# A change to a kernel

A Trainium2 kernel in raw Bass for eight cores. Each change is traced through the code before it is run; then its result is given, and at the end why.

## The inputs

From the reference program:

~~~python
kernel_name = 'mk_macaron_d2_jaxref_r8_dd94d2'
~~~

The reference program's inputs, by name, type and shape, before any split over the cores:

~~~text
L0_attn_x_bld: float32 [16, 512, 128]
L0_attn_Wq: float32 [128, 16, 64]
L0_attn_Wkv_down: float32 [128, 32]
L0_attn_Wk_up: float32 [32, 16, 64]
L0_attn_Wv_up: float32 [32, 16, 64]
L0_attn_Wout: float32 [16, 64, 128]
L0_ffn_gate_w: float32 [128, 8]
L0_ffn_gate_b: float32 [8]
L0_ffn_expert_w: float32 [8, 128, 128]
L0_ffn_expert_b: float32 [8, 128]
L1_attn_w_qkv: float32 [128, 3072]
L1_attn_w_out: float32 [1024, 128]
L1_attn_b_out: float32 [128]
L1_attn_w_th: float32 [16, 16]
L1_ffn_prototypes: float32 [32, 128]
L1_ffn_B: float32 [32, 16, 128]
L1_ffn_A: float32 [32, 128, 16]
L1_ffn_bias: float32 [32, 128]
L1_ffn_temp: float32 []
~~~

## The kernel

This version passes the check below. Parts that the changes do not touch are left out, as marked.

~~~python
import concourse.bass as bass
from concourse import mybir
from contextlib import ExitStack
F32 = mybir.dt.float32
BF16 = mybir.dt.bfloat16
F32R = mybir.dt.float32r
ALU = mybir.AluOpType
ACT = mybir.ActivationFunctionType
AX = mybir.AxisListType
P = 128
CORES = 8
NB, L, D = 16 // CORES, 512, 128
NT = L // P
H, HD = 16, 64
HG = 4
NG = H // HG
NC = H // 2
NE = 8
LD = 32
NPROTO, RANK = 32, 16
NR = NPROTO * RANK
QW = 32
NW = L // QW
KW = 65
DL = P // H
EPS = 1e-5
GATE_MIN = 0.1
MASKED = -1e30
BIG = 1e30
def bc(ap, dim, n):
    shape = list(ap.shape)
    return ap.unsqueeze(dim).broadcast_to(shape[:dim] + [n] + shape[dim:])
class Signal:
    def __init__(self, nc, name, per=1):
        self.sem, self.per = nc.alloc_semaphore(name), per
    def at(self, use, k=None):
        return use * self.per + (self.per if k is None else k)
class Chain(Signal):
    def begin(self, use):
        self.count = use * self.per
    def step(self):
        self.count += 1
        return self.count
class Side:
    def __init__(self, stages):
        self.stages, self.plan = stages, []
        self.start([], 1)
    def start(self, plan, slots):
        assert not self.plan
        self.plan, self.length, self.slots, self.slot = list(plan), len(plan), slots, 0
    def run_to(self, left):
        while len(self.plan) > left:
            stage, use, b, t = self.plan.pop(0)
            self.stages[stage](use, b, t)
    def tick(self, n=1):
        self.slot += n
        self.run_to(max(0, self.length - self.length * self.slot // self.slots))
    def finish(self):
        self.run_to(0)
# ... lines 60 to 89 left out
    def pool_rstd(self, pool, u):
        nc, m = self.nc, self.m
        pool.wait_ge(self.stats_done.sem, self.stats_done.at(u))
        nc.gpsimd.tensor_tensor(self.var_eps[:, :], self.var[:, :], m.eps[:, :], ALU.add).then_inc(self.ve_done.sem, 1)
        pool.wait_ge(self.ve_done.sem, self.ve_done.at(u))
        nc.gpsimd.tensor_tensor(self.rstd[:, :], self.var_eps[:, :], m.neg_half[:, :], ALU.pow).then_inc(self.rstd_done.sem, 1)
# ... lines 96 to 105 left out
    def tensor(self, pe, u, bank):
        nc, m = self.nc, self.m
        pe.wait_ge(self.xn_done.sem, self.xn_done.at(u))
        for k in range(NT):
            last = nc.tensor.transpose(bank[:, k * P:(k + 1) * P], self.xn[:, k, :], m.ident[:, :])
        last.then_inc(self.turned.sem, 1)
    def scalar(self, act, u, bank, xnT):
        act.wait_ge(self.turned.sem, self.turned.at(u))
        self.nc.scalar.copy(xnT, bank[:, 0:L]).then_inc(self.out.sem, 1)
class Moe:
    TICKS = 21
    TILE_AT = (10, 14, 16, 18)
    def __init__(self, nc, sb, m):
        self.nc, self.m = nc, m
        self.norm = Norm(nc, sb, m, "moe")
        self.lg = sb("moe_logits", [P, NT, NE])
        self.ex = sb("moe_exp", [P, NT, NE])
        self.small = sb("moe_small", [P, 6, NT])
        self.w = sb("moe_w", [P, NT, 32])
# ... lines 125 to 137 left out
    def mixed(self, use, k):
        return self.mix.at(use, 4 * (k + 1) + (k > 0))
    def vector(self, dve):
# ... lines 141 to 151 left out
        def add_high(use, b, k):
            dve.wait_ge(mix.sem, self.mixed(use, k))
            dve.wait_ge(self.summed.sem, self.summed.at(use, k + 1))
            xk = m.x[:, b * NT + k, :]
            nc.vector.tensor_tensor(xk, xk, self.total[:, k % 2], ALU.add).then_inc(self.done.sem, 1)
        def tick(use, b, t):
# ... lines 158 to 167 left out
            elif t == 6:
                gate.begin(use)
                dve.wait_ge(self.logits.sem, self.logits.at(use))
                nc.vector.tensor_tensor(lg[:, :, :], m.side[1][:, 0:NT * NE].rearrange("p (k e) -> p k e", e=NE),
                                        bc(m.gate_b[:, :], 1, NT), ALU.add).then_inc(gate.sem, 1)
                dve.wait_ge(gate.sem, gate.step())
                nc.vector.tensor_reduce(small[:, 0, :], lg[:, :, :], AX.X, ALU.max).then_inc(gate.sem, 1)
                dve.wait_ge(gate.sem, gate.step())
                nc.vector.tensor_tensor(lg[:, :, :], lg[:, :, :], bc(small[:, 0, :], 2, NE), ALU.subtract).then_inc(self.centred.sem, 1)
            elif t == 8:
                dve.wait_ge(self.e_done.sem, self.e_done.at(use))
# ... lines 179 to 181 left out
                dve.wait_ge(gate.sem, gate.step())
                nc.vector.tensor_tensor(ex[:, :, :], ex[:, :, :], bc(small[:, 2, :], 2, NE), ALU.mult).then_inc(gate.sem, 1)
                dve.wait_ge(gate.sem, gate.step())
                nc.vector.scalar_tensor_tensor(lg[:, :, :], ex[:, :, :], GATE_MIN, ex[:, :, :],
# ... lines 186 to 193 left out
                dve.wait_ge(gate.sem, gate.step())
                nc.vector.scalar_tensor_tensor(w[:, :, 0:NE], lg[:, :, :], 0.5, bc(small[:, 5, :], 2, NE),
                                               ALU.mult, ALU.mult).then_inc(self.w_done.sem, 1)
                mix.begin(use)
                dve.wait_ge(self.w_done.sem, self.w_done.at(use))
            elif t == 12:
                dve.wait_ge(self.bias_ps.sem, self.bias_ps.at(use))
                dve.wait_ge(mix.sem, mix.count)
                xb = m.x[:, b * NT:(b + 1) * NT, :]
                nc.vector.tensor_tensor(xb, xb, m.side[0].rearrange("p (k o) -> p k o", o=D), ALU.add).then_inc(mix.sem, 1)
                mix.step()
            if t in self.TILE_AT:
                add_low(use, b, self.TILE_AT.index(t))
            if t in (14, 16, 18, 20):
                add_high(use, b, (t - 14) // 2)
        return tick
    def scalar(self, act):
        nc, m = self.nc, self.m
        def tick(use, b, t):
            if t == 4:
                self.norm.scalar(act, use, m.side[0], self.xnT[:, :])
            elif t == 7:
                act.wait_ge(self.centred.sem, self.centred.at(use))
                nc.scalar.activation(self.ex[:, :, :], self.lg[:, :, :], ACT.Exp).then_inc(self.e_done.sem, 1)
            elif t == 10:
                act.wait_ge(self.wt_ps.sem, self.wt_ps.at(use))
                nc.scalar.copy(self.wT[:, :], m.side[1][:, 0:P]).then_inc(self.wt_sb.sem, 1)
            elif t in (12, 14, 16, 18):
                k = (t - 12) // 2
                act.wait_ge(self.w_done.sem, self.w_done.at(use))
                act.wait_ge(self.y_high.sem, self.y_high.at(use, k + 1))
                if k >= 2:
                    act.wait_ge(self.summed.sem, self.summed.at(use, k - 1))
                for e in range(4, NE):
                    last = nc.scalar.activation(self.part[:, k % 2, e - 4], m.side[1][:, (e - 4) * D:(e - 3) * D],
                                                ACT.Copy, scale=self.w[:, k, e:e + 1])
                last.then_inc(self.parts.sem, 1)
        return tick
    def pool(self, pool):
        nc = self.nc
        def tick(use, b, t):
            if t == 1:
                self.norm.pool_rstd(pool, use)
            elif t in (13, 15, 17, 19):
                k = (t - 13) // 2
                q = k % 2
                pool.wait_ge(self.parts.sem, self.parts.at(use, k + 1))
                nc.gpsimd.tensor_tensor(self.sum2[:, q], self.part[:, q, 0:2], self.part[:, q, 2:4], ALU.add).then_inc(self.pairs.sem, 1)
                pool.wait_ge(self.pairs.sem, self.pairs.at(use, k + 1))
                if k >= 2:
                    pool.wait_ge(self.done.sem, self.done.at(use, k - 1))
                nc.gpsimd.tensor_tensor(self.total[:, q], self.sum2[:, q, 0], self.sum2[:, q, 1], ALU.add).then_inc(self.summed.sem, 1)
        return tick
    def tensor(self, pe):
        nc, m, norm = self.nc, self.m, self.norm
        def experts(k, half, signal):
            nc.tensor.matmul(m.side[half], self.xnT[:, k * P:(k + 1) * P], m.expert_w[:, half * L:(half + 1) * L],
                             start=True, stop=True).then_inc(signal.sem, 1)
        def tick(use, b, t):
            if t == 3:
                if use in m.side_free_for_moe:
                    pe.wait_ge(*m.side_free_for_moe[use])
                norm.tensor(pe, use, m.side[0])
            elif t == 5:
                pe.wait_ge(norm.out.sem, norm.out.at(use))
                for k in range(NT):
                    last = nc.tensor.matmul(m.side[1][:, k * NE:(k + 1) * NE], self.xnT[:, k * P:(k + 1) * P],
                                            m.gate_w[:, :], start=True, stop=True)
                last.then_inc(self.logits.sem, 1)
            elif t == 9:
                pe.wait_ge(self.w_done.sem, self.w_done.at(use))
                nc.tensor.transpose(m.side[1][:, 0:P], self.w[:, :, :].rearrange("p k e -> p (k e)"),
                                    m.ident[:, :]).then_inc(self.wt_ps.sem, 1)
                experts(0, 0, self.y_low)
            elif t == 11:
                pe.wait_ge(self.wt_sb.sem, self.wt_sb.at(use))
                experts(0, 1, self.y_high)
                pe.wait_ge(self.mix.sem, self.mixed(use, 0))
                nc.tensor.matmul(m.side[0], self.wT[:, :], m.expert_b[:, :, :].rearrange("p k o -> p (k o)"),
                                 start=True, stop=True).then_inc(self.bias_ps.sem, 1)
            elif t in (13, 15, 17):
                k = (t - 11) // 2
                pe.wait_ge(self.mix.sem, self.mixed(use, k - 1) + (k == 1))
                experts(k, 0, self.y_low)
                pe.wait_ge(self.parts.sem, self.parts.at(use, k))
                experts(k, 1, self.y_high)
        return tick
class Proto:
    TICKS = 25
    LAST = 2 * NB - 1
    def __init__(self, nc, sb, m):
        self.nc, self.m = nc, m
        self.norm = Norm(nc, sb, m, "proto")
        t = lambda name: sb("proto_" + name, [P, NT, NPROTO])
        self.squares_out = sb("proto_squares_out", [P, NT, D])
        self.x2 = sb("proto_x2", [P, NT])
        self.d2, self.eq, self.rest, self.key = t("d2"), t("eq"), t("rest"), t("key")
        self.first, self.second, self.w = t("first"), t("second"), t("w")
        self.dist = sb("proto_dist", [P, 2, NT])
        self.small = sb("proto_small", [P, 10, NT])
        self.wT = sb("proto_wT", [P, P])
        self.hw = sb("proto_hw", [P, 2, NPROTO, RANK])
        self.hwT = sb("proto_hwT", [P, NR // P, L])
        self.xnT = sb("proto_xnT", [P, L])
        s = lambda name, per=1: Signal(nc, "proto_" + name, per)
        self.cross, self.sq, self.pair_done, self.dist_done = s("cross_products"), s("xn_squares"), s("two_smallest"), s("distances")
        self.gap, self.e_done, self.w_done = s("distance_gap"), s("second_exp"), s("weights")
        self.wt_ps, self.wt_sb = s("weightsT"), s("weightsT_copied")
        self.h, self.hw_done, self.ht, self.ht_sb = s("down", NT), s("down_weighted", NT), s("downT", NT), s("downT_copied", NT)
        self.o, self.done = s("up"), s("x_added")
        self.near = Chain(nc, "proto_distance_steps", 3)
        self.top = Chain(nc, "proto_nearest_steps", 16)
    def down_bank(self, use, k):
        return self.m.main[k] if use == self.LAST else self.m.side[0]
    def turn_bank(self, use, k):
        return self.m.main[NT + k % 2] if use == self.LAST else self.m.side[1]
    def vector(self, dve):
        nc, m, norm = self.nc, self.m, self.norm
        d2, eq, key, first, second, small, top, near = self.d2, self.eq, self.key, self.first, self.second, self.small, self.top, self.near
        def smallest(value, onehot, at, done):
            v, kmax = small[:, at, :], small[:, at + 1, :]
            nc.vector.tensor_reduce(v, value, AX.X, ALU.min).then_inc(top.sem, 1)
            dve.wait_ge(top.sem, top.step())
            nc.vector.tensor_tensor(eq[:, :, :], value, bc(v, 2, NPROTO), ALU.is_equal).then_inc(top.sem, 1)
            dve.wait_ge(top.sem, top.step())
            nc.vector.tensor_tensor(key[:, :, :], eq[:, :, :], bc(m.rank_back[:, :], 1, NT), ALU.mult).then_inc(top.sem, 1)
            dve.wait_ge(top.sem, top.step())
            nc.vector.tensor_reduce(kmax, key[:, :, :], AX.X, ALU.max).then_inc(top.sem, 1)
            dve.wait_ge(top.sem, top.step())
            nc.vector.tensor_tensor(onehot, key[:, :, :], bc(kmax, 2, NPROTO), ALU.is_equal).then_inc(done.sem, 1)
        def weigh(use, k):
            dve.wait_ge(self.h.sem, self.h.at(use, k + 1))
            if k >= 2:
                dve.wait_ge(self.ht.sem, self.ht.at(use, k - 1))
            nc.vector.tensor_tensor(self.hw[:, k % 2], self.down_bank(use, k).rearrange("p (n r) -> p n r", r=RANK),
                                    bc(self.w[:, k, :], 2, RANK), ALU.mult).then_inc(self.hw_done.sem, 1)
        def tick(use, b, t):
            if t == 0:
                if use:
                    dve.wait_ge(self.done.sem, self.done.at(use - 1))
                dve.wait_ge(*m.x_for_proto[use])
                norm.vector_stats(dve, use, b)
            elif t == 2:
                norm.vector_apply(dve, use, b)
            elif t == 6:
                near.begin(use)
                dve.wait_ge(self.cross.sem, self.cross.at(use))
                nc.vector.scalar_tensor_tensor(d2[:, :, :], m.side[1][:, 0:P].rearrange("p (k n) -> p k n", n=NPROTO),
                                               -2.0, bc(m.proto_sq[:, :], 1, NT), ALU.mult, ALU.add).then_inc(near.sem, 1)
                dve.wait_ge(near.sem, near.step())
                dve.wait_ge(self.sq.sem, self.sq.at(use))
                nc.vector.tensor_tensor(d2[:, :, :], d2[:, :, :], bc(self.x2[:, :], 2, NPROTO), ALU.add).then_inc(near.sem, 1)
                dve.wait_ge(near.sem, near.step())
# ... lines 347 to 406 left out
    def pool(self, pool):
        nc, m = self.nc, self.m
        def tick(use, b, t):
            if t == 1:
                self.norm.pool_rstd(pool, use)
            elif t == 9:
                pool.wait_ge(self.pair_done.sem, self.pair_done.at(use))
                nc.gpsimd.tensor_tensor(self.dist[:, :, :], self.small[:, 0:3:2, :], m.half[:, :, :], ALU.pow).then_inc(self.dist_done.sem, 1)
        return tick
    def tensor(self, pe):
        nc, m, norm = self.nc, self.m, self.norm
        def down(use, k):
            if k and use != self.LAST:
                pe.wait_ge(self.hw_done.sem, self.hw_done.at(use, k))
            nc.tensor.matmul(self.down_bank(use, k), self.xnT[:, k * P:(k + 1) * P], m.BT[:, :, :].rearrange("p c r -> p (c r)"),
                             start=True, stop=True).then_inc(self.h.sem, 1)
# ... lines 423 to 433 left out
        def up(use, k):
            pe.wait_ge(self.ht_sb.sem, self.ht_sb.at(use, k + 1))
            for q in range(NR // P):
                last = nc.tensor.matmul(m.side[0][:, k * D:(k + 1) * D], self.hwT[:, q, k * P:(k + 1) * P], m.AT[:, q, :],
                                        start=False, stop=(k == NT - 1 and q == NR // P - 1), skip_group_check=True)
            if k == NT - 1:
                last.then_inc(self.o.sem, 1)
# ... lines 441 to 472 left out
class Fold:
    TICKS = 7
    def __init__(self, nc, sb, m):
# ... lines 476 to 482 left out
        self.per_g = nc.dram_tensor("products_per_g", [H, D, D], F32, kind="Internal").ap()
        self.per_h = nc.dram_tensor("products_per_h", [H, D, D], F32, kind="Internal").ap()
# ... lines 485 to 507 left out
        def mix(n):
            if n:
                pe.wait_ge(self.copied.sem, n)
            nc.tensor.matmul(m.side[(n + 1) % 2], m.kron[:, :, :].rearrange("p h l -> p (h l)"),
                             m.rows[:, n * L:(n + 1) * L], start=True, stop=True).then_inc(self.products.sem, 1)
# ... lines 513 to 528 left out
        def copy_mixed(n):
            act.wait_ge(self.products.sem, n + 2)
            nc.scalar.copy(m.fold_buf[:, n * L:(n + 1) * L], m.side[(n + 1) % 2]).then_inc(self.copied.sem, 1)
# ... lines 532 to 543 left out
    def pool(self, pool):
        return lambda use, b, t: None
    def sync(self, sp):
        m = self.m
        sp.dma_start(self.per_g.rearrange("g d o -> d g o"), m.fold_buf[:, :].rearrange("p (g o) -> p g o", o=D)).then_inc(self.rows_out.sem, 16)
        sp.wait_ge(self.rows_out.sem, 16)
        sp.dma_start(m.rows[:, :], self.per_g.rearrange("g (l e) o -> (g l) (e o)", l=DL)).then_inc(self.rows_in.sem, 16)
        sp.wait_ge(self.rows_in.sem, 16)
        sp.wait_ge(self.copied.sem, 5)
        sp.dma_start(self.per_h.rearrange("h (l e) o -> (h l) (e o)", l=DL), m.fold_buf[:, :]).then_inc(self.m1_out.sem, 16)
        sp.wait_ge(self.m1_out.sem, 16)
        sp.dma_start(m.M1[:, :, :], self.per_h.rearrange("h d o -> d h o")).then_inc(self.m1_in.sem, 16)
        sp.wait_ge(self.m1_in.sem, 16)
class Latent:
    NU = NT * NG
    UNITS = NB * NU
    STEPS = UNITS + 5
    NPJ = H + 2
    NORM_STEP = 9
    PROLOGUE = 5 + 2 + HG
# ... lines 564 to 578 left out
    def allocate(self, sb):
# ... lines 580 to 589 left out
        self.zT = sb("latent_zT", [P, NB, NT, NG, P])
        self.psS, self.psJ, self.psZ = self.m.main[0:2], self.m.main[2:5], self.m.main[5][:, 0:P]
    def unit(self, u):
        return u // self.NU, u % NT, u % self.NU // NT
    def halves(self, u):
        before = sum(1 + (v % NT >= 2) for v in range(u))
        n = (self.unit(u)[1] + 1) * P
        return before, [(0, n)] if n <= 2 * P else [(0, 2 * P), (2 * P, n)]
    def turns(self, u):
        return [("turn", u, k) for k in range(self.unit(u)[1] + 1)] if 0 <= u < self.UNITS else []
    def projections(self, step):
        group, i = step // NT + 1, step % NT
        if step >= self.UNITS - NT:
            return []
        b, g = divmod(group, NG)
        jobs = ([[0], [1, 2], [3], [4, 5]] if g == 0 else [[2 + g * HG + j] for j in range(HG)])[i]
        return [("proj", b, n) for n in jobs]
    def outs(self, u):
        return [("out", self.unit(u)[0], self.unit(u)[1])] if 0 <= u < self.UNITS and self.unit(u)[2] == NG - 1 else []
    def by_dve(self, job):
        qb, k = self.unit(job[1])[1], job[2]
        return (qb == 3 and k in (1, 3)) or (qb == 2 and k == 1)
    def bank(self, job):
        return self.psJ[self.jobs.index(job) % 3]
    def turned_through(self, u):
        return sum(j[1] <= u for j in self.turn_jobs)
    def copies(self, dve, n):
        return sum(self.by_dve(j) == dve for j in self.turn_jobs[:n])
# ... lines 618 to 640 left out
        def maximum(u, j):
            if u >= self.UNITS:
                return
            dve.wait_ge(self.scores.sem, self.scores.at(u, j + 1))
            nc.vector.tensor_reduce(self.nmax[:, u % 2, j:j + 1], self.psS[(u * HG + j) % 2][:, 0:(self.unit(u)[1] + 1) * P],
                                    AX.X, ALU.max, negate=True).then_inc(self.mx.sem, 1)
        def invert(u):
            if 0 <= u < self.UNITS:
                dve.wait_ge(self.exp.sem, self.exp.at(u))
                nc.vector.reciprocal(self.rinv[:, u % 4, :], self.rsum[:, u % 4, :]).then_inc(self.inv.sem, 1)
        def copy_back(jobs):
            for job in jobs:
                if self.by_dve(job):
                    _, u, k = job
                    dve.wait_ge(self.turned.sem, self.turn_jobs.index(job) + 1)
                    nc.vector.tensor_copy(self.pT[:, u % 2, k, :], self.bank(job)).then_inc(self.back[True].sem, 1)
        def add(outs):
            for job in outs:
                _, b, qb = job
                dve.wait_ge(self.o.sem, self.o.at(b, qb + 1))
                xq = m.x[:, b * NT + qb, :]
                nc.vector.tensor_tensor(xq, xq, self.bank(job)[:, 0:D], ALU.add).then_inc(self.added.sem, 1)
# ... lines 663 to 696 left out
        def raise_(b, n):
            if n != 1:
                act.wait_ge(self.proj.sem, self.proj.at(b, n + 1))
                nc.scalar.copy(self.qS[:, (n - 2) % (2 * HG), :] if n else self.latS[:, b, :],
                               self.bank(("proj", b, n))).then_inc(self.high.sem, 1)
# ... lines 702 to 710 left out
        def copy_back(jobs):
            for job in jobs:
                if not self.by_dve(job):
                    _, u, k = job
                    act.wait_ge(self.turned.sem, self.turn_jobs.index(job) + 1)
                    nc.scalar.copy(self.pT[:, u % 2, k, :], self.bank(job)).then_inc(self.back[False].sem, 1)
        def copy_z(u):
            if 0 <= u < self.UNITS:
                b, qb, g = self.unit(u)
                act.wait_ge(self.z.sem, self.z.at(u))
                nc.scalar.copy(self.zT[:, b, qb, g, :], self.psZ).then_inc(self.z_sb.sem, 1)
# ... lines 722 to 749 left out
        def normalise(u):
            if 0 <= u < self.UNITS:
                pool.wait_ge(self.inv.sem, self.inv.at(u))
                for start, end in self.halves(u)[1]:
                    pu = self.p[:, u % 4, :, start:end]
                    nc.gpsimd.tensor_tensor(pu, pu, bc(self.rinv[:, u % 4, :], 2, end - start), ALU.mult).then_inc(self.normed.sem, 1)
# ... lines 756 to 769 left out
        def take(job):
            n, planned = next(taken)
            assert planned == job, (planned, job)
            if n >= 3:
                pe.wait_ge(*self.freed(self.jobs[n - 3]))
            return self.psJ[n % 3]
        def turn_norm(b):
            norm.tensor(pe, b, take(("norm", b, 0)))
# ... lines 778 to 857 left out
class Local:
    NBK, WB = L // P, P // QW
    NPJ = H + NG
# ... lines 861 to 873 left out
    def allocate(self, sb):
# ... lines 875 to 885 left out
        self.rinv = sb("local_rinv", [P, 2, H])
        self.psS, self.psP, self.psZ = self.m.main[0:2], self.m.main[2:4], self.m.main[4:6]
    def xnT_of(self, b):
        return self.xnT[:, b % 2, QW - 1:QW - 1 + L]
    def copy_projection(self, copy, b, n):
        if n < H:
            return copy(self.qT[:, n, :], self.psZ[n % 2][:, :])
        w = (n - H) * self.WB
        return copy(self.xwin[:, b % 2, w:w + self.WB, :], self.psZ[n % 2][0:KW, :].rearrange("k (w d) -> k w d", d=D))
# ... lines 895 to 919 left out
        def windows(b):
            dve.wait_ge(norm.out.sem, norm.out.at(b))
            xnT, kwin = self.xnT[:, b % 2], self.kwin[:, b % 2]
            nc.vector.tensor_copy(kwin[:, :, 0:QW], xnT[:, 0:L].rearrange("p (w k) -> p w k", k=QW))
            nc.vector.tensor_copy(kwin[:, :, QW:2 * QW], xnT[:, QW:QW + L].rearrange("p (w k) -> p w k", k=QW))
            nc.vector.tensor_copy(kwin[:, :, 2 * QW:KW], bc(xnT[:, QW - 1:QW], 1, NW)).then_inc(self.keys.sem, 1)
        def projection(b, n):
            dve.wait_ge(self.proj.sem, self.proj.at(b, n + 1))
            self.copy_projection(nc.vector.tensor_copy, b, n).then_inc(self.proj_dve.sem, 1)
            side.tick()
        def maximum(b, u):
            bk, g = divmod(u, NG)
            dve.wait_ge(self.scores.sem, self.scores.at(b, u + 1))
            nc.vector.tensor_reduce(self.nmax[:, bk % 2, g * HG:(g + 1) * HG],
                                    self.psS[u % 2][:, 0:HG * KW].rearrange("p (h k) -> p h k", k=KW),
                                    AX.X, ALU.max, negate=True).then_inc(self.mx.sem, 1)
        def invert(b, u):
            bk, g = divmod(u, NG)
            dve.wait_ge(self.exp.sem, self.exp.at(b, u + 1))
            hs = slice(g * HG, (g + 1) * HG)
            nc.vector.reciprocal(self.rinv[:, bk % 2, hs], self.rsum[:, bk % 2, hs]).then_inc(self.inv.sem, 1)
        def copy_z(b, n):
            dve.wait_ge(self.z.sem, self.z.at(b, n + 1))
            nc.vector.tensor_copy(self.zT[:, :, n * QW:(n + 1) * QW], self.psZ[1][:, :].rearrange("p (h q) -> p h q", q=QW)).then_inc(self.z_dve.sem, 1)
        def copy_back(b, u):
            bk, g = divmod(u, NG)
            dve.wait_ge(self.turned.sem, self.turned.at(b, u + 1))
            nc.vector.tensor_copy(self.pT[:, bk % 2, g * HG:(g + 1) * HG, :],
                                  self.psP[1][0:KW, :].rearrange("k (h q) -> k h q", q=P)).then_inc(self.back_dve.sem, 1)
# ... lines 949 to 1025 left out
        def projection(b, n):
            act.wait_ge(self.proj.sem, self.proj.at(b, n + 1))
            self.copy_projection(nc.scalar.copy, b, n).then_inc(self.proj_act.sem, 1)
            side.tick()
# ... lines 1030 to 1037 left out
        def copy_z(b, n):
            act.wait_ge(self.z.sem, self.z.at(b, n + 1))
            nc.scalar.copy(self.zT[:, :, n * QW:(n + 1) * QW], self.psZ[0][:, :].rearrange("p (h q) -> p h q", q=QW)).then_inc(self.z_act.sem, 1)
        def copy_back(b, u):
            bk, g = divmod(u, NG)
            act.wait_ge(self.turned.sem, self.turned.at(b, u + 1))
            nc.scalar.copy(self.pT[:, bk % 2, g * HG:(g + 1) * HG, :],
                           self.psP[0][0:KW, :].rearrange("k (h q) -> k h q", q=P)).then_inc(self.back_act.sem, 1)
# ... lines 1046 to 1166 left out
        for g in range(NG):
            turn(0, g)
        for b in range(NB):
            for bk in range(1, self.NBK):
                u, w = bk * NG, (bk - 1) * self.WB
                score(b, u)
                side.tick()
                if bk > 1:
                    turn(b, u - 1)
                side.tick()
                score(b, u + 1)
                side.tick()
                attend(b, w)
                side.tick()
                score(b, u + 2)
                side.tick()
                attend(b, w + 1)
                side.tick()
                score(b, u + 3)
                side.tick()
                attend(b, w + 2)
                side.tick()
                turn(b, u)
                side.tick()
                attend(b, w + 3)
                side.tick()
                turn(b, u + 1)
                side.tick()
                turn(b, u + 2)
                side.tick()
            more = b + 1 < NB
            pe.wait_ge(self.z_dve.sem, self.z_dve.at(b, 6))
            if more:
                side.finish()
                norm.tensor(pe, b + 1, self.psZ[1])
                pe.wait_ge(norm.out.sem, norm.out.at(b + 1))
            pe.wait_ge(self.z_act.sem, self.z_act.at(b, 6))
            if more:
                project(b + 1, 0)
                project(b + 1, 1)
            turn(b, H - 1)
            if more:
                for n in range(2, self.NPJ):
                    project(b + 1, n)
            for g in range(NG):
                if more:
                    score(b + 1, g)
                attend(b, NW - self.WB + g)
            if more:
                pe.wait_ge(self.back_act.sem, self.back_act.at(b))
                pe.wait_ge(self.back_dve.sem, self.back_dve.at(b))
                turn(b + 1, 0)
                turn(b + 1, 1)
            pe.wait_ge(self.z_act.sem, self.z_act.at(b))
            nc.tensor.matmul(self.psZ[0][:, 0:2], m.M_first[:, :], self.xnT[:, b % 2, QW - 1:QW + 1], start=True, stop=True).then_inc(self.first.sem, 1)
            pe.wait_ge(self.z_dve.sem, self.z_dve.at(b))
            for h in range(H):
                last = nc.tensor.matmul(self.psZ[1][:, :], m.M1[:, h, :], self.zT[:, h, :], start=(h == 0), stop=(h == H - 1))
            last.then_inc(self.o.sem, 1)
            if more:
                turn(b + 1, 2)
                turn(b + 1, 3)
            pe.wait_ge(self.o_sb.sem, self.o_sb.at(b))
            for k in range(NT):
                last = nc.tensor.transpose(self.psZ[1][:, k * D:(k + 1) * D], self.ot[:, k * P:(k + 1) * P], m.ident[:, :])
            last.then_inc(self.oT.sem, 1)
            side.finish()
            side.start(m.after_local[b], self.SLOTS1)
        side.finish()
def prepare(nc, m, a, sb, side_of):
    sem = lambda name: nc.alloc_semaphore("prep_" + name)
    cleared, filled, ident_ready = sem("cleared"), sem("filled"), sem("ident_ready")
    causal_ready, rows_cleared, window_steps, masks_ready = sem("masks_causal"), sem("masks_cleared"), sem("window_steps"), sem("masks_ready")
    made, copied = sem("made"), sem("copied")
    first_loaded, bias_loaded = sem("first_weights_loaded"), sem("biases_loaded")
    latent_loaded, proto_loaded, local_loaded = sem("latent_weights_loaded"), sem("proto_weights_loaded"), sem("local_weights_loaded")
    wqkv = sb("wqkv", [P, 3, NC, P])
    wo1 = sb("wo1", [P, NC, D])
    wo0 = sb("wo0", [P, NC, D])
    wq0 = sb("wq0", [P, NC, P])
    wku = sb("wku", [LD, NC, P])
    wvu = sb("wvu", [LD, NC, P])
    Bn = sb("Bn", [P, NR // P, P])
    An = sb("An", [P, NR])
    protos = sb("protos", [NPROTO, P])
    T1 = sb("T1", [P, 3, NC, P])
    T0q = sb("T0q", [P, NC, P])
    T0k = sb("T0k", [P, NC, LD])
    T0v = sb("T0v", [P, NC, LD])
    causal = sb("causal32", [P, P])
    window = sb("window32", [P, 2, HG, KW])
    back = sb("rank_int", [P, NPROTO], mybir.dt.int32)
    first_loads = [
        (m.gate_w[:, :], a["gate_w"]),
        (m.gate_b[:, :], a["gate_b"].partition_broadcast(P)),
        (m.expert_w[:, :].rearrange("d (e o) -> d e o", o=D), a["expert_w"].rearrange("e d o -> d e o")),
    ]
    latent_loads = [
        (wq0[:, :, :].rearrange("p c n -> p (c n)"), a["Wq0"].rearrange("d h k -> d (h k)")),
        (wku[:, :, :].rearrange("p c n -> p (c n)"), a["Wk_up"].rearrange("d h k -> d (h k)")),
        (wvu[:, :, :].rearrange("p c n -> p (c n)"), a["Wv_up"].rearrange("d h k -> d (h k)")),
        (wo0[:, :, :], a["Wout0"].rearrange("h k o -> (h k) o").rearrange("(c p) o -> p c o", p=P)),
        (m.Wdown[:, :].rearrange("d (r c) -> d r c", c=LD), bc(a["Wkv_down"], 1, HG)),
    ]
    proto_loads = [
        (protos[:, :], a["prototypes"]),
        (Bn[:, :, :], a["Bf"].rearrange("n r i -> (n r) i").rearrange("(c p) i -> p c i", p=P)),
        (An[:, :].rearrange("o (n r) -> o n r", r=RANK), a["Af"].rearrange("n o r -> o n r")),
        (m.temp[:, 0:1], a["temp"].partition_broadcast(P)),
    ]
    local_loads = [(wqkv[:, w, :, :].rearrange("p c n -> p (c n)"), a["w_qkv"][:, w * H * HD:(w + 1) * H * HD]) for w in range(3)]
    local_loads += [
        (wo1[:, :, :], a["w_out"].rearrange("(c p) o -> p c o", p=P)),
        (m.b_out[:, :], a["b_out"].rearrange("(o u) -> o u", u=1)),
    ]
    local_loads += [(m.th_rows[g * DL:(g + 1) * DL, :], a["w_th"][g].partition_broadcast(DL)) for g in range(H)]
    all_latent, all_proto, all_local = ((s, 16 * len(x)) for s, x in
                                        ((latent_loaded, latent_loads), (proto_loaded, proto_loads), (local_loaded, local_loads)))
    transposes = [(T0q[:, q:q + 4, :], [wq0[:, c, :] for c in range(q, q + 4)], all_latent) for q in (0, 4)]
    transposes += [(T0k[:, :, :], [wku[:, c, :] for c in range(NC)], all_latent),
                   (T0v[:, :, :], [wvu[:, c, :] for c in range(NC)], all_latent),
                   (m.protoT[:, :], [protos[:, :]], all_proto),
                   (m.BT[:, :, :], [Bn[:, c, :] for c in range(NR // P)], all_proto),
                   (m.AT[:, :, :], [An[:, c * P:(c + 1) * P] for c in range(NR // P)], all_proto)]
    n_latent = 4
    first_local = len(transposes)
    transposes += [(T1[:, w, q:q + 4, :], [wqkv[:, w, c, :] for c in range(q, q + 4)], all_local) for w in range(3) for q in (0, 4)]
    banks, moe_ticks = m.main, len(m.first_side)
    halves = [(s, q) for s in range(2) for q in (0, 4)]
    with nc.Block() as block:
        @block.sync
        def _(sp):
            x_view = lambda b: a["x_in"][b].rearrange("(k p) d -> p k d", p=P)
            sp.dma_start(m.x[:, 0:NT, :], x_view(0)).then_inc(m.x_loaded[0], 16)
            for dst, src in first_loads:
                sp.dma_start(dst, src).then_inc(first_loaded, 16)
            for dst, src in latent_loads:
                sp.dma_start(dst, src).then_inc(latent_loaded, 16)
            for dst, src in proto_loads:
                sp.dma_start(dst, src).then_inc(proto_loaded, 16)
            sp.wait_ge(cleared, 2)
            for k in range(NT):
                sp.dma_start(m.expert_b[32 * k:32 * k + NE, k, :], a["expert_b"]).then_inc(bias_loaded, 16)
            for b in range(1, NB):
                sp.dma_start(m.x[:, b * NT:(b + 1) * NT, :], x_view(b)).then_inc(m.x_loaded[b], 16)
            for dst, src in local_loads:
                sp.dma_start(dst, src).then_inc(local_loaded, 16)
            for k in range(NT):
                sp.dma_start(m.proto_b[32 * k:32 * k + NPROTO, k, :], a["bias1"]).then_inc(bias_loaded, 16)
            sp.wait_ge(bias_loaded, 2 * NT * 16)
            for s, n in (all_latent, all_proto, all_local, *((x, 16) for x in m.x_loaded)):
                sp.wait_ge(s, n)
        @block.gpsimd
        def _(pool):
            side = side_of("pool", pool)
            side.start(m.first_side, moe_ticks)
            for tile, value in ((m.ident[:, :], 0.0), (m.neg_half[:, :], -0.5), (m.eps[:, :], EPS),
                                (m.half[:, :, :], 0.5), (m.ones[:, :], 1.0)):
                nc.gpsimd.memset(tile, value).then_inc(filled, 1)
            nc.gpsimd.memset(m.expert_b[:, :, :], 0.0).then_inc(cleared, 1)
            nc.gpsimd.memset(m.proto_b[:, :, :], 0.0).then_inc(cleared, 1)
            pool.wait_ge(filled, 5)
            nc.gpsimd.affine_select(out=m.ident[:, :], in_=m.ident[:, :], compare_op=ALU.not_equal, fill=1.0,
                                    base=0, pattern=[[-1, P]], channel_multiplier=1).then_inc(ident_ready, 1)
            side.tick(2)
            nc.gpsimd.memset(causal[:, :], 0.0).then_inc(rows_cleared, 1)
            nc.gpsimd.memset(window[:, :, :, :], 0.0).then_inc(rows_cleared, 1)
            nc.gpsimd.iota(back[:, :], pattern=[[-1, NPROTO]], base=NPROTO, channel_multiplier=0).then_inc(rows_cleared, 1)
            pool.wait_ge(rows_cleared, 3)
            nc.gpsimd.affine_select(out=causal[:, :], in_=causal[:, :], compare_op=ALU.is_ge, fill=MASKED,
                                    base=0, pattern=[[-1, P]], channel_multiplier=1).then_inc(causal_ready, 1)
            for j in range(P // QW):
                q = slice(j * QW, (j + 1) * QW)
                own = window[q, :, :, QW:2 * QW].rearrange("p a h k -> p (a h) k")
                nc.gpsimd.affine_select(out=own, in_=own, compare_op=ALU.is_ge, fill=MASKED,
                                        base=0, pattern=[[0, 2 * HG], [-1, QW]], channel_multiplier=1).then_inc(window_steps, 1)
                pool.wait_ge(window_steps, 1 + 2 * j)
                top = window[q, :, :, 0:16].rearrange("p a h k -> p (a h) k")
                nc.gpsimd.affine_select(out=top, in_=top, compare_op=ALU.is_ge, fill=MASKED,
                                        base=15, pattern=[[0, 2 * HG], [0, 16]], channel_multiplier=-1).then_inc(window_steps, 1)
                pool.wait_ge(window_steps, 2 + 2 * j)
            nc.gpsimd.memset(window[0:QW, 0, :, 0:QW], MASKED).then_inc(window_steps, 1)
            pool.wait_ge(window_steps, 1 + 2 * (P // QW))
            pool.wait_ge(causal_ready, 1)
            pool.wait_ge(ident_ready, 1)
            nc.gpsimd.tensor_copy(m.causal[:, :], causal[:, :]).then_inc(masks_ready, 1)
            nc.gpsimd.tensor_copy(m.window[:, :, :, :], window[:, :, :, :]).then_inc(masks_ready, 1)
            nc.gpsimd.tensor_copy(m.identb[:, :], m.ident[:, :]).then_inc(masks_ready, 1)
            nc.gpsimd.tensor_copy(m.rank_back[:, :], back[:, :]).then_inc(masks_ready, 1)
            side.finish()
        @block.vector
        def _(dve):
            side = side_of("vector", dve)
            side.start(m.first_side, moe_ticks)
            side.tick(6)
            dve.wait_ge(first_loaded, 16 * len(first_loads))
            side.finish()
        @block.scalar
        def _(act):
            side = side_of("scalar", act)
            side.start(m.first_side, moe_ticks)
            count = 0
            def next_bank():
                nonlocal count
                act.wait_ge(made, count + 1)
                count += 1
                return banks[(count - 1) % len(banks)]
            def copy_transposes(groups):
                for dst, srcs, _ in groups:
                    rows = sum(x.shape[0] for x in srcs)
                    src = next_bank()[:, 0:rows]
                    if len(dst.shape) == 3:
                        src = src.rearrange("p (c n) -> p c n", c=len(srcs))
                    nc.scalar.copy(dst, src).then_inc(copied, 1)
                    side.tick()
            copy_transposes(transposes[:first_local])
            Wqk0 = m.Wqk0[:, :, :].rearrange("p (c s) (r n) -> p c s r n", s=2, n=LD)
            for s in range(2):
                bank = next_bank()
                for r in range(HG):
                    last = nc.scalar.mul(Wqk0[:, :, s, r, :], bank[:, 0:NC * LD].rearrange("p (c n) -> p c n", c=NC), HD ** -0.5)
                last.then_inc(copied, 1)
                side.tick()
            for s in range(2):
                bank = next_bank()
                for j in (s, s + 2):
                    rows = slice(j * LD, (j + 1) * LD)
                    last = nc.scalar.copy(m.Wvo0[rows, :, :], bank[rows, :].rearrange("p (g o) -> p g o", o=D))
                last.then_inc(copied, 1)
                side.tick()
            copy_transposes(transposes[first_local:])
            Wqk1 = m.Wqk1[:, :, :].rearrange("p (c s) n -> p c s n", s=2)
            for s, q in halves:
                nc.scalar.mul(Wqk1[:, q:q + 4, s, :], next_bank().rearrange("p (c n) -> p c n", c=4), HD ** -0.5).then_inc(copied, 1)
                side.tick()
            per_g = m.fold_buf[:, :].rearrange("p (c s o) -> p c s o", s=2, o=D)
            for s, q in halves:
                nc.scalar.copy(per_g[:, q:q + 4, s, :], next_bank().rearrange("p (c o) -> p c o", c=4)).then_inc(copied, 1)
                side.tick()
            nc.scalar.copy(m.M_first[:, :], next_bank()[:, 0:D]).then_inc(copied, 1)
            side.finish()
        @block.tensor
        def _(pe):
            side = side_of("tensor", pe)
            side.start(m.first_side, moe_ticks)
            count = 0
            def next_bank():
                nonlocal count
                if count >= len(banks):
                    pe.wait_ge(copied, count - len(banks) + 1)
                count += 1
                return banks[(count - 1) % len(banks)]
            def transpose(groups):
                for _, srcs, loaded in groups:
                    pe.wait_ge(*loaded)
                    bank, rows = next_bank(), srcs[0].shape[0]
                    for j, src in enumerate(srcs):
                        last = nc.tensor.transpose(bank[:, j * rows:(j + 1) * rows], src, m.ident[0:rows, 0:rows])
                    last.then_inc(made, 1)
                    side.tick()
            pe.wait_ge(ident_ready, 1)
            transpose(transposes[:first_local])
            pe.wait_ge(copied, n_latent)
            for s in range(2):
                k, bank = slice(s * HD, (s + 1) * HD), next_bank()
                for c in range(NC):
                    last = nc.tensor.matmul(bank[:, c * LD:(c + 1) * LD], T0q[k, c, :], T0k[k, c, :], start=True, stop=True)
                last.then_inc(made, 1)
                side.tick()
            for s in range(2):
                k, bank = slice(s * HD, (s + 1) * HD), next_bank()
                for c in range(NC):
                    j, g = (2 * c + s) % HG, (2 * c + s) // HG
                    last = nc.tensor.matmul(bank[j * LD:(j + 1) * LD, g * D:(g + 1) * D], T0v[k, c, :],
                                            wo0[k, c, :], start=True, stop=True)
                last.then_inc(made, 1)
                side.tick()
            transpose(transposes[first_local:])
            pe.wait_ge(copied, len(transposes) + 4)
            for s, q in halves:
                k, bank = slice(s * HD, (s + 1) * HD), next_bank()
                for j in range(4):
                    last = nc.tensor.matmul(bank[:, j * P:(j + 1) * P], T1[k, 0, q + j, :], T1[k, 1, q + j, :], start=True, stop=True)
                last.then_inc(made, 1)
                side.tick()
            for s, q in halves:
                k, bank = slice(s * HD, (s + 1) * HD), next_bank()
                for j in range(4):
                    last = nc.tensor.matmul(bank[:, j * D:(j + 1) * D], T1[k, 2, q + j, :], wo1[k, q + j, :], start=True, stop=True)
                last.then_inc(made, 1)
                side.tick()
            bank = next_bank()
            for c in range(NC):
                last = nc.tensor.matmul(bank[:, 0:D], T1[:, 2, c, :], wo1[:, c, :], start=(c == 0), stop=(c == NC - 1))
            last.then_inc(made, 1)
            side.finish()
def program(nc, x_in, Wq0, Wkv_down, Wk_up, Wv_up, Wout0, gate_w, gate_b, expert_w, expert_b,
            w_qkv, w_out, b_out, w_th, prototypes, Bf, Af, bias1, temp, out):
    inputs = locals()
    stored = nc.alloc_semaphore("stored")
    ctx = ExitStack()
    with ctx:
        class m:
            pass
        def allocator(stack):
            return lambda name, shape, dt=F32: stack.enter_context(nc.sbuf_tensor(name, shape, dt))
        sb = allocator(ctx)
        m.x = sb("x_res", [P, NB * NT, D])
        m.ident = sb("ident", [P, P])
        m.neg_half = sb("neg_half", [P, NT])
        m.eps = sb("eps", [P, NT])
        m.half = sb("half", [P, 2, NT])
        m.gate_w = sb("gate_w", [P, NE])
        m.gate_b = sb("gate_b", [P, NE])
        m.expert_w = sb("expert_w", [P, NE * D])
        m.expert_b = sb("expert_b", [P, NT, D])
        m.rank_back = sb("rank_back", [P, NPROTO])
        m.protoT = sb("protoT", [P, NPROTO])
        m.proto_sq = sb("proto_sq", [P, NPROTO])
        m.proto_b = sb("proto_b", [P, NT, D])
        m.temp = sb("temp", [P, 2])
        m.neg_inv_t = sb("neg_inv_t", [P, 1])
        m.BT = sb("BT", [P, NR // P, P])
        m.AT = sb("AT", [P, NR // P, D])
        m.Wqk0 = sb("Wqk0", [P, H, HG * LD])
        m.Wvo0 = sb("Wvo0", [P, H // HG, D])
        m.Wdown = sb("Wdown", [P, HG * LD])
        m.Wqk1 = sb("Wqk1", [P, H, D])
        m.M1 = sb("M1", [P, H, D])
        m.M_first = sb("M_first", [P, D])
        m.b_out = sb("b_out", [P, 1])
        m.identb = sb("identb", [P, P], BF16)
        m.causal = sb("causal", [P, P], BF16)
        m.window = sb("window", [P, 2, HG, KW], BF16)
        banks = [ctx.enter_context(nc.psum_tensor(f"bank{i}", [P, L], F32))[:, :] for i in range(8)]
        m.main, m.side = banks[0:6], banks[6:8]
        m.x_loaded = [nc.alloc_semaphore(f"x{b}_loaded") for b in range(NB)]
        m.moe, m.proto = moe, proto = Moe(nc, sb, m), Proto(nc, sb, m)
        fold, latent, local = Fold(nc, sb, m), Latent(nc, m), Local(nc, m)
        m.x_for_moe = [(m.x_loaded[0], 16), (m.x_loaded[1], 16), (latent.added.sem, latent.added.at(0)), (latent.added.sem, latent.added.at(1))]
        m.x_for_proto = [(moe.done.sem, moe.done.at(2)), (moe.done.sem, moe.done.at(3)),
                         (local.added.sem, local.added.at(0)), (local.added.sem, local.added.at(1))]
        m.side_free_for_fold = (moe.done.sem, moe.done.at(1))
        m.side_free_for_moe = {2: (fold.copied.sem, 5)}
        def ticks(name, stage, use, b):
            return [(name, use, b, t) for t in range(stage.TICKS)]
        m.first_side = ticks("moe", moe, 0, 0)
        beside_latent0 = ticks("moe", moe, 1, 1) + ticks("fold", fold, 0, 0)
        beside_latent1 = ticks("moe", moe, 2, 0) + ticks("proto", proto, 0, 0)
        beside_local0 = ticks("moe", moe, 3, 1) + ticks("proto", proto, 1, 1)
        m.after_local = [ticks("proto", proto, 2 + b, b) for b in range(NB)]
        SWITCH = latent.NU + 5
        FIRST_STEPS = latent.NORM_STEP
        def side_steps(side, s):
            if s == SWITCH:
                side.finish()
                side.start(beside_latent1, 4 * (latent.STEPS - SWITCH))
        m.side_steps = side_steps
        def side_of(engine, eng):
            programs = {"vector": lambda x: x.vector(eng), "scalar": lambda x: x.scalar(eng),
                        "pool": lambda x: x.pool(eng), "tensor": lambda x: x.tensor(eng)}[engine]
            return Side({"moe": programs(moe), "proto": programs(proto), "fold": programs(fold)})
        with ExitStack() as fold_stack:
            fsb = allocator(fold_stack)
            m.ones = fsb("ones", [P, P])
            m.fold_buf = fsb("fold_buf", [P, H * D])
            m.rows = fsb("rows", [P, H * D])
            m.th_rows = fsb("th_rows", [P, H])
            m.row_mask = fsb("row_mask", [P, DL])
            m.kron = fsb("kron", [P, H, DL])
            m.proto2 = fsb("proto2", [P, NPROTO])
            with ExitStack() as stack:
                prepare(nc, m, inputs, allocator(stack), side_of)
            nc.all_engine_barrier()
            with ExitStack() as stack:
                latent.allocate(allocator(stack))
                with nc.Block() as block:
                    @block.sync
                    def _(sp):
                        fold.sync(sp)
                    @block.gpsimd
                    def _(pool):
                        side = side_of("pool", pool)
                        side.start(beside_latent0, latent.PROLOGUE + 4 * FIRST_STEPS)
                        latent.pool(pool, side)
                    @block.vector
                    def _(dve):
                        side = side_of("vector", dve)
                        side.start(beside_latent0, latent.PROLOGUE + 4 * FIRST_STEPS)
                        latent.vector(dve, side)
                    @block.scalar
                    def _(act):
                        side = side_of("scalar", act)
                        side.start(beside_latent0, latent.PROLOGUE + 4 * FIRST_STEPS)
                        latent.scalar(act, side)
                    @block.tensor
                    def _(pe):
                        side = side_of("tensor", pe)
                        side.start(beside_latent0, latent.PROLOGUE + 4 * FIRST_STEPS)
                        latent.tensor(pe, side)
        nc.all_engine_barrier()
        with ExitStack() as stack:
            local.allocate(allocator(stack))
            with nc.Block() as block:
                @block.sync
                def _(sp):
                    for b in range(NB):
                        sp.wait_ge(proto.done.sem, proto.done.at(2 + b))
                        sp.dma_start(out[b].rearrange("(k p) d -> p k d", p=P), m.x[:, b * NT:(b + 1) * NT, :]).then_inc(stored, 16)
                    sp.wait_ge(stored, 16 * NB)
                @block.gpsimd
                def _(pool):
                    side = side_of("pool", pool)
                    side.start(beside_local0, local.SLOTS0)
                    local.pool(pool, side)
                @block.vector
                def _(dve):
                    side = side_of("vector", dve)
                    side.start(beside_local0, local.SLOTS0)
                    local.vector(dve, side)
                @block.scalar
                def _(act):
                    side = side_of("scalar", act)
                    side.start(beside_local0, local.SLOTS0)
                    local.scalar(act, side)
                @block.tensor
                def _(pe):
                    side = side_of("tensor", pe)
                    side.start(beside_local0, local.SLOTS0)
                    local.tensor(pe, side)
_INS = ['L0_attn_x_bld', 'L0_attn_Wq', 'L0_attn_Wkv_down', 'L0_attn_Wk_up', 'L0_attn_Wv_up', 'L0_attn_Wout',
        'L0_ffn_gate_w', 'L0_ffn_gate_b', 'L0_ffn_expert_w', 'L0_ffn_expert_b', 'L1_attn_w_qkv', 'L1_attn_w_out',
        'L1_attn_b_out', 'L1_attn_w_th', 'L1_ffn_prototypes', 'L1_ffn_B', 'L1_ffn_A', 'L1_ffn_bias', 'L1_ffn_temp']
def kernel(**inputs):
# ... lines 1601 to 1604 left out
    for name in _INS:
# ... lines 1606 to 1614 left out
        args.append(nc.dram_tensor(f"in_{name}", shape, mybir.dt.from_np(a.dtype), kind="ExternalInput").ap())
    out = nc.dram_tensor("out", (NB, L, D), F32, kind="ExternalOutput").ap()
# ... lines 1617 to 1621 left out
~~~

## The check

Each version is built for the chip and then run in the instruction-level simulator with its race detector on. The run must end, and the outputs must be finite and agree with the reference within bounds. A version can fail by a data race, a semaphore race, a deadlock, NaN or inf, wrong values, a read of memory that it has not written, or a refusal by the build. The simulator fills memory that was never written with NaN and refuses most reads of bytes that still belong to an earlier tile.

## Change 1, to the kernel above

~~~diff
--- before.py
+++ after.py
@@ -1291,7 +1291,7 @@
     n_latent = 4
     first_local = len(transposes)
     transposes += [(T1[:, w, q:q + 4, :], [wqkv[:, w, c, :] for c in range(q, q + 4)], all_local) for w in range(3) for q in (0, 4)]
-    banks, moe_ticks = m.main, len(m.first_side)
+    banks, moe_ticks, before_local = m.main, len(m.first_side), first_local + 4
     halves = [(s, q) for s in range(2) for q in (0, 4)]
     with nc.Block() as block:
         @block.sync
@@ -1364,7 +1364,7 @@
         @block.scalar
         def _(act):
             side = side_of("scalar", act)
-            side.start(m.first_side, moe_ticks)
+            side.start(m.first_side, before_local)
             count = 0
             def next_bank():
                 nonlocal count
@@ -1408,7 +1408,7 @@
         @block.tensor
         def _(pe):
             side = side_of("tensor", pe)
-            side.start(m.first_side, moe_ticks)
+            side.start(m.first_side, before_local)
             count = 0
             def next_bank():
                 nonlocal count
~~~

### Trace

1. The hunks, in order.
   - Hunk 1 adds `before_local = first_local + 4`. `transposes` has 2+1+1+1+1+1 = 7 entries at that point, so `before_local` is 11. `moe_ticks` stays 21.
   - Hunk 2: scalar's side plan gets 11 slots instead of 21.
   - Hunk 3: the same for tensor. Pool and vector keep 21. No buffer, bank or semaphore changes; only the places of the Moe use 0 ticks (banks `m.side`, `expert_w`, `expert_b`, `gate_w`) move among the preparation work.

2. Pacing. `run_to(max(0, 21 - 21*slot//11))` gives 1, 3, 5, 7, 9, 11, 13, 15, 17, 19, 21 ticks done after slots 1 to 11. Slot 1 runs t0, slot 2 t1-2, slot 3 t3-4, slot 4 t5-6, slot 5 t7-8, slot 6 t9-10, slot 7 t11-12, slot 11 t19-20. Before, slot s ran just t = s-1, so t11 fell at slot 12. Afterwards the plan is empty and `run_to(0)` does nothing, so later ticks and `finish()` are harmless.

3. Can tensor and scalar now block each other?
   - Slot 3: tensor t3 waits `xn_done`, from vector's `side.tick(6)` (t0 to t5) and pool's `side.tick(2)`, which includes t1. Scalar t4 follows copy 3, whose `made` 3 precedes tensor's tick.
   - Slot 4: tensor t5 needs `norm.out`, from scalar slot 3.
   - Slot 6: tensor t9 needs `w_done`. Vector gets there after `e_done`, from scalar t7 in slot 5. Scalar t10 needs `wt_ps` from tensor t9.
   - Slot 7: tensor is on its seventh bank, `copied` >= 1, met. t11 needs `wt_sb`, from scalar slot 6. Scalar t12 needs `y_high` 1, from that t11.
   - Slot 8: tensor first waits `copied` 4, met by scalar's first four copies. t13 needs `parts` 1, from scalar slot 7. Scalar t14 needs `y_high` 2, from tensor t13.
   - Slots 9 and 10: t15 needs `parts` 2 and t17 needs `parts` 3, from scalar slots 8 and 9. Scalar t16 and t18 need `summed` 1 and 2 from pool's `side.finish()`, which its mask work reaches without waiting on tensor or scalar.
   No cycle appears in the printed waits. `add_low` is partly left out and is not guessed at.

4. Who loads what the moved ticks read? `expert_w` at t9 comes after `w_done`, and vector passes `dve.wait_ge(first_loaded, 16 * len(first_loads))` before its t6. That closes for `expert_w`.

5. `gate_w` at tensor t5: vector's first six ticks precede its `first_loaded` wait, so `norm.out` proves nothing about the load. Tensor has waited `all_latent` by slot 4; before, slot 6 had also waited `all_proto`. Both lists are issued on the same SP queue after `first_loads`. The Trainium skill's page "DMA: Bandwidth & Descriptors" says the completion increment is a strongly ordered write landing after every earlier write from that SDMA engine, but not across engines a smaller transfer does not use. `gate_w` and the latent weights `wq0` span 128 partitions, so 16 engines each. The full `latent_loaded` count therefore covers `gate_w`. The support is indirect, yet it survives the move.

6. Does the same argument hold for `expert_b`? Tensor t11 reads all of `m.expert_b[:, :, :]` as the moving operand. Its writers are pool's memset and four DMAs into `m.expert_b[32 * k:32 * k + NE, k, :]`, which increment `bias_loaded`. SP issues these after `proto_loads`, behind `sp.wait_ge(cleared, 2)`. The only wait on `bias_loaded` is SP's own `sp.wait_ge(bias_loaded, 2 * NT * 16)`.
   - Before: t11 ran at slot 12. Slots 1-7 are the first transposes, 8-11 the two matmul pairs, and slot 12 follows `transposes[7]`, with `pe.wait_ge(*all_local)`. `local_loads` are issued after the `expert_b` DMAs and include 128-partition transfers, so that wait carried the bias load by queue order.
   - After: t11 runs at slot 7, behind `transposes[6]` (`m.AT`), which waits `all_proto`. Those transfers are issued before the `expert_b` DMAs, so their completion says nothing about them.

7. Could another wait at t11 supply the edge? `wt_sb` leads to scalar t10 and tensor t9. `mixed(use, 0)` leads to vector's work on weights and expert products, whose printed waits reach `first_loaded` and `x_loaded[0]`, both for DMAs issued before `expert_b`. Scalar's `made` comes from tensor itself. Pool's memset is ordered ahead, through `filled`/`ident_ready` at most; it reaches SP, not back from SP. `bias_loaded` is a local of `prepare`, out of reach of Moe's unseen lines. The DMA writes and the matmul read are therefore unordered.

8. The remaining moved accesses: t13 to t20 use `side` banks, `xnT`, `part` and `total`, guarded by their own waits. `wT` is guarded by `wt_sb`. The preparation work uses `m.main`, so the banks stay disjoint.

9. Weighing: the missing edge on `expert_b` exists on every schedule. Wrong values would need the read actually to land early, although the long gate chain may let the small DMAs finish first in simulated time. A race detector reports the unordered pair either way. The forecast is a data race between the `expert_b` loads and the bias matmul of tick 11.

Verdict before the run: it fails with a data race (chance of passing: 7 in 100).

### Result

The version failed with a data race.

~~~text
RaceCondition: Single-core race (core 0)
READ(expert_b) without proper synchronization with prior op WRITE(expert_b) that updates prep_biases_loaded to 16, but this READ only waited on prep_biases_loaded >= 0. The prior op is SDMA packets on HWDGE queue of SP (qSPDynamicHW) engines 0,1,2,3,4,5,6,7 (#13 on engine 0).
Prior Instruction I-60 :  SP DMACopy out=[dt.float32@expert_b_set:[[512, 8], [1, 128]]] in=[dt.float32@in_L0_ffn_expert_b_set:[[128, 8], [1, 128]]] queue=qSPDynamicHW mode=Copy oob_is_err=True cce_op=AluOpType.bypass single_packet=False ant_dge_precooked=True  update:S[prep_biases_loaded]+=16
Current Instruction I-430 :  PE Matmult out=[dt.float32@bank6_set:[[512, 128], [1, 512]]] in=[dt.float32@expert_b_set:[[512, 128], [1, 512]], dt.float32@moe_wT_set:[[128, 128], [1, 128]]] start_tensor_calc=True stop_tensor_calc=True tile_size=(128, 128) tile_position=(0, 0)  update:S[moe_bias_product]++1
~~~

## Trying a fix

Step 6 found it: I-60 is one of the four `expert_b` DMAs counted on `prep_biases_loaded`, and I-430 is tick 11's bias matmul, in slot 7 behind `all_proto`. Counting those loads in `proto_loaded` closes it; `bias_loaded` >= 64 would also admit `proto_b` increments.

~~~diff
--- before.py
+++ after.py
@@ -1283,4 +1283,5 @@
     all_latent, all_proto, all_local = ((s, 16 * len(x)) for s, x in
                                         ((latent_loaded, latent_loads), (proto_loaded, proto_loads), (local_loaded, local_loads)))
+    all_proto = (proto_loaded, all_proto[1] + 16 * NT)
     transposes = [(T0q[:, q:q + 4, :], [wq0[:, c, :] for c in range(q, q + 4)], all_latent) for q in (0, 4)]
     transposes += [(T0k[:, :, :], [wku[:, c, :] for c in range(NC)], all_latent),
@@ -1307,5 +1308,5 @@
             sp.wait_ge(cleared, 2)
             for k in range(NT):
-                sp.dma_start(m.expert_b[32 * k:32 * k + NE, k, :], a["expert_b"]).then_inc(bias_loaded, 16)
+                sp.dma_start(m.expert_b[32 * k:32 * k + NE, k, :], a["expert_b"]).then_inc(proto_loaded, 16)
             for b in range(1, NB):
                 sp.dma_start(m.x[:, b * NT:(b + 1) * NT, :], x_view(b)).then_inc(m.x_loaded[b], 16)
@@ -1314,5 +1315,5 @@
             for k in range(NT):
                 sp.dma_start(m.proto_b[32 * k:32 * k + NPROTO, k, :], a["bias1"]).then_inc(bias_loaded, 16)
-            sp.wait_ge(bias_loaded, 2 * NT * 16)
+            sp.wait_ge(bias_loaded, NT * 16)
             for s, n in (all_latent, all_proto, all_local, *((x, 16) for x in m.x_loaded)):
                 sp.wait_ge(s, n)
~~~

`all_proto` becomes 4 + 4 loads, 128 counts, the full total of `proto_loaded`, so no partial count can race. Tensor waits for it before `m.protoT` in slot 5, ahead of tick 11. SP needs `cleared` 2 first, which pool gives without waiting on tensor, so no cycle forms. `bias_loaded` keeps four `proto_b` loads, 64. The remaining risk is a second fault in the moved ticks or left-out lines. Chance of passing: 91 in 100.

The patched version passed the check.

The run confirms that counting the four `expert_b` loads in `proto_loaded` closes the race with all 11 slots kept; a chip was not tried. The patch cures the fault and orders slightly more than needed: the `m.protoT` transpose of slot 5, and everything behind it on PE, now waits for the bias rows and, through SP, for `cleared`, although tick 11 needs them only in slot 7. The hunks were not tested singly.

## Why change 1 failed

The rule comes from the message and the Trainium skill's page "DMA: Bandwidth & Descriptors": a read needs a wait that carries the completion of the DMA that wrote its bytes. Before the change that wait was `all_local` in slot 12. The 128-partition local loads came later on the same SP rings and used all 16 engines, so their semaphore writes landed after every `expert_b` write. The change put tick 11 in slot 7, behind `all_latent` and `all_proto` alone, and SP issues the loads that these two count before it issues the `expert_b` loads.

On a chip. The failing version is exposed there too: nothing holds the matmul until the rows land, so it could use zeros or partial rows. Whether it would in a given run was not tested on a chip.

The trace in hindsight. The forecast was right, and by the real cause. Step 6 decided it: slot 7 behind `all_proto` against slot 12 behind `all_local`; step 7 ruled out other edges.

Step 7 is loose in one aside: pool's memset is ordered "through `filled`/`ident_ready` at most". The `expert_b` memset increments `cleared`, not `filled`, which counts the memsets of five other tiles. Of the two only `ident_ready`, posted by a Pool instruction queued behind that memset, could carry it to tensor; `cleared` carries it to SP, ahead of the DMAs. The forecast does not rest on this.

Step 7 also calls `x_loaded[0]` part of the "printed waits"; the Moe line that would wait on it is left out. Step 3 left `add_low` open. The patched version keeps the 11 slots and passes, which settles the doubts over deadlock and, for the checker, over `gate_w`.

To carry over. When side work is moved earlier on one queue, list each DMA-loaded buffer it reads, find the wait that covered it at the old place, and check that this wait or another one covers it at the new place. Here the cover was a wait for later loads on the same SP queue, and the move put the read ahead of it.
